# A change to a kernel

A Trainium2 kernel in raw Bass. Each change is traced through the code before it is run; then its result is given, and at the end why.

## The inputs

From the reference program:

~~~python
kernel_name = 'mk_prb_d1_jaxref_r4_8826d1'
_drawn_inputs = setup_inputs
def setup_inputs(seed: int=0):
    np.random.seed(seed)
    _w = jnp.asarray
    def _L0_attn_setup():
        import jax, jax.numpy as jnp
        import numpy as np
        DT_RANK = 64
        D_STATE = 16
        DIM_INNER = 256
        IN_FEATURES = 256
        def _combine(c1, c2):
            a1, b1 = c1
            a2, b2 = c2
            return (a1 * a2, a2 * b1 + b2)
        key = jax.random.key(seed)
        ks = jax.random.split(key, 4)
        B, L = (4, 512)
        x = jax.random.normal(ks[0], (B, L, IN_FEATURES), dtype=jnp.float32)
        W_deltaBC = jax.random.normal(ks[1], (DT_RANK + 2 * D_STATE, IN_FEATURES), dtype=jnp.float32) / np.sqrt(IN_FEATURES)
        W_dt = jax.random.normal(ks[2], (DIM_INNER, DT_RANK), dtype=jnp.float32) / np.sqrt(DT_RANK)
        b_dt = jax.random.normal(ks[3], (DIM_INNER,), dtype=jnp.float32) * 0.01
        A_log = jnp.log(jnp.tile(jnp.arange(1, D_STATE + 1, dtype=jnp.float32), (DIM_INNER, 1)))
        D_param = jnp.ones((DIM_INNER,), dtype=jnp.float32)
        return {'x': x, 'W_deltaBC': W_deltaBC, 'W_dt': W_dt, 'b_dt': b_dt, 'A_log': A_log, 'D_param': D_param}
    _L0_attn_in = _L0_attn_setup()
    def _L0_ffn_setup():
        import jax, jax.numpy as jnp
        import numpy as np
        B, S, H, E, K, F = (4, 512, 256, 8, 128, 1024)
        key = jax.random.key(seed)
        k0, k1, k2, k3 = jax.random.split(key, 4)
        sc = lambda d: 1.0 / np.sqrt(d).astype(np.float32)
        return {'x': jax.random.normal(k0, (B, S, H), jnp.float32), 'Wg': jax.random.normal(k1, (E, H), jnp.float32) * sc(H), 'W1': jax.random.normal(k2, (E, H, F), jnp.float32) * sc(H), 'b1': jnp.zeros((E, F), jnp.float32), 'W2': jax.random.normal(k3, (E, F, H), jnp.float32) * sc(F), 'b2': jnp.zeros((E, H), jnp.float32)}
    _L0_ffn_in = _L0_ffn_setup()
    _d = {'L0_attn_x': _L0_attn_in['x'], 'L0_attn_W_deltaBC': _L0_attn_in['W_deltaBC'], 'L0_attn_W_dt': _L0_attn_in['W_dt'], 'L0_attn_b_dt': _L0_attn_in['b_dt'], 'L0_attn_A_log': _L0_attn_in['A_log'], 'L0_attn_D_param': _L0_attn_in['D_param'], 'L0_ffn_Wg': _L0_ffn_in['Wg'], 'L0_ffn_W1': _L0_ffn_in['W1'], 'L0_ffn_b1': _L0_ffn_in['b1'], 'L0_ffn_W2': _L0_ffn_in['W2'], 'L0_ffn_b2': _L0_ffn_in['b2']}
    _x0 = _d['L0_attn_x']
    _d['L0_attn_x'] = jax.random.normal(jax.random.fold_in(jax.random.key(seed), 1), (32, 512, 256), dtype=_x0.dtype)
    del _x0
    return _d
def setup_inputs(seed=0):
    import zlib
    import numpy as np
    out = dict(_drawn_inputs(seed))
    spreads = {'L0_attn_D_param': (1.0, 0.2), 'L0_ffn_b1': (0.0, 0.8), 'L0_ffn_b2': (0.0, 0.764)}
    factors = {'L0_attn_b_dt': 8.0}
    for name, (base, spread) in spreads.items():
        noise = np.random.default_rng([zlib.crc32(name.encode()), seed]).standard_normal(out[name].shape)
        drawn = base * np.exp(spread * noise) if base else spread * noise
        out[name] = jnp.asarray(drawn.astype(out[name].dtype))
    for name, factor in factors.items():
        out[name] = (out[name] * factor).astype(out[name].dtype)
    return out
~~~

## The kernel

This version passes the check below. Parts that the changes do not touch are left out, as marked.

~~~python
import numpy as np
import concourse.bass as bass
from concourse import mybir
from contextlib import ExitStack
F32 = mybir.dt.float32
BF16 = mybir.dt.bfloat16
F32R = mybir.dt.float32r
U32 = mybir.dt.uint32
I32 = mybir.dt.int32
ALU = mybir.AluOpType
ACT = mybir.ActivationFunctionType
AX = mybir.AxisListType
P = 128
NB, T, D = 32, 512, 256
R, N = 64, 16
# ... lines 16 to 21 stand in the diff
SLOTS = 4
STEPS = N // SLOTS
BODY = 4
BU = BODY * SLOTS
NJ = NB // BODY
NU = NB * SLOTS
LATE = 6
EPS = 1e-5
GATE = 4
ROWS = 2 * GATE
EARLY = {NB: (0,), NB + 1: (1,), NB + 2: (2,), NB + 3: (3,), NB + 6: (4,), NB + 7: (5,)}
LEAD = 6
def wait(eng, sem, value):
    if not (isinstance(value, int) and value <= 0):
        eng.wait_ge(sem, value)
def there(index, count):
    return not isinstance(index, int) or 0 <= index < count
def build(nc, x, wdbc, wdt, bdt, alog, dpar, wg, w1, b1, w2, b2, out):
    ctx = ExitStack()
    with ctx:
        def sb(name, shape, dt=F32):
            return ctx.enter_context(nc.sbuf_tensor(name, shape, dt))
        def bank(name):
            return ctx.enter_context(nc.psum_tensor(name, [P, 512], F32))
# ... lines 46 to 52 stand in the diff
        xn_tiles = xn_rows.rearrange("(b c p) d -> b p c d", p=P, c=TC)
        w1_tiles = w1.rearrange("e (c p) f -> e p c f", p=P)
        w2_tiles = w2.rearrange("e (c p) d -> e p c d", p=P)
        ident = sb("ident", [P, P])
        pick = sb("pick", [3 * 2 * N, 2 * N], BF16)
# ... lines 58 to 69 stand in the diff
        w2_sb = sb("w2_sb", [P, 2, FC, D])
        decay = sb("decay", [P, 2, STEPS, HC, T])
        xnt = sb("xnt", [P, 2, HC, T])
        xr = sb("xr", [P, TC, D])
        delta = sb("delta", [P, 2, HC, T])
        du = sb("du", [P, 2, HC, T])
        skip = sb("skip", [P, HC, T])
        c_all = sb("c_all", [P, 2, STEPS, T])
        prod = sb("prod", [P, 4, HC, T])
# ... lines 79 to 89 stand in the diff
        hid = sb("hid", [P, 2, FC, UT])
        og = sb("og", [P, 2, UB, D])
        idx_all = sb("idx_all", [P, 2 * P], U32)
        gate_all = sb("gate_all", [P, 2 * P])
# ... lines 94 to 96 left out
        xtr = delta[:, :, :, :]
        hflat = hid[:, :, :, :].rearrange("p a f t -> p (a f t)")
        at = [0]
        def small(*shape):
            n = int(np.prod(shape))
            at[0] += n
            t = hflat[:, at[0] - n:at[0]]
            return t.rearrange("p (a b) -> p a b", a=shape[0]) if len(shape) == 2 else t.rearrange(
                "p (a b c) -> p a b c", a=shape[0], b=shape[1])
        probs = small(TC, NB, E)
        stats, mv = small(4, TC, 6), small(4, TC, 2)
# ... lines 108 to 116 stand in the diff
        row_f = sb("row_f", [P, 2])
        b2_f = prod[0:E, 1, 0, 0:D]
        b2_hi, b2_mid, b2_lo = (prod[0:E, 1, 1, i * D // 2:(i + 1) * D // 2].bitcast(BF16) for i in range(3))
        bank_b = bank("bank_b")
        bank_t = bank("bank_t")
        bank_x = ctx.enter_context(nc.psum_tensor("bank_x", [P, 2, HC * T], F32))
        bank_lw = ctx.enter_context(nc.psum_tensor("bank_l", [P, 2, T], F32))
        bank_l = [bank_lw[:, 0, :], bank_lw[:, 1, :]]
        tr_banks = [bank_lw[:, :, :], bank_x[:, 0].rearrange("p (c t) -> p c t", c=HC)]
        lg_banks = [bank_x[:, 1, 0:T], bank_x[:, 1, T:2 * T]]
        params_in = sem("params_in")
        b1_in = sem("b1_in")
        ident_made = sem("ident_made")
        pick_made = sem("pick_made")
# ... lines 131 to 137 stand in the diff
        b2_moved = sem("b2_moved")
        x_in = [sem(f"x_in{i}") for i in range(4)]
        resid_out = [sem(f"resid_out{i}") for i in range(2)]
        rows_out = [sem(f"rows_out{i}") for i in range(4)]
# ... lines 142 to 144 left out
        rstd_done = sem("rstd_done")
        shift_done = sem("shift_done")
        xn_done = sem("xn_done")
        last_chunk = sem("last_chunk")
# ... lines 149 to 155 stand in the diff
        lexp_done = sem("lexp_done")
        lnorm = sem("lnorm")
        probs_done = sem("probs_done")
        probs_tr = sem("probs_tr")
        work_in = sem("work_in")
        round_op = sem("round_op")
        picks = sem("picks")
        picks_tr = sem("picks_tr")
        picks_done = sem("picks_done")
# ... lines 165 to 179 stand in the diff
        delta_done = sem("delta_done")
        du_done = sem("du_done")
# ... lines 182 to 188 stand in the diff
        prod_done = sem("prod_done")
        sum_done = sem("sum_done")
        y_tr = sem("y_tr")
        yrow_done = sem("yrow_done")
# ... lines 193 to 205 left out
        def expert_of(u):
            return u // 8 % E
        def through(emit, count):
            for j in range(count + 1):
# ... lines 210 to 212 left out
        def _(sp):
            def held(sem, value):
                wait(sp, sem, value)
            def load_w1(e, par, free):
                held(up_done, free)
                sp.dma_start(w1_sb[:, par], w1_tiles[e]).then_inc(w1_in[par], 16)
# ... lines 219 to 224 stand in the diff
                    if b == HALF + ROWS:
                        load_w1(0, 0, 0)
                    if there(b, NB):
                        held(xn_done, b - 3)
                        held(last_chunk, b - 3)
                        sp.dma_start(xin[:, r % 4], x_tiles[b]).then_inc(x_in[r % 4], 16)
                    if there(b - 3, NB):
# ... lines 232 to 241 stand in the diff
            load_w2(0, 0, 0)
            def load_rows(b):
                held(rows_out[b % 4], (b // 4 + 1) * 16)
                held(xr_tr, (b - 2) * HC)
                sp.dma_start(xr[:], xn_tiles[b]).then_inc(xr_in, 16)
            load_rows(2)
            def residual(part):
                rows = slice(part * UB, part * UB + UB)
# ... lines 250 to 277 stand in the diff
                for k in range(BU):
                    m, sl = k // SLOTS, k % SLOTS
                    u, b = j * BU + k, j * BODY + m
                    if not there(b, NB):
# ... lines 282 to 293 stand in the diff
                        continue
                    if j == 0:
                        for part in (0, 1):
                            residual(HALF // UB + 2 * m + part)
                    if m == 0:
                        load_w1((j * 2 + 1) % E, 1, j * BU * 4)
                        load_w2((j * 2 + 1) % E, 1, j * BU)
                    if m == 2 and there(j + 1, NJ):
                        load_w1((j * 2 + 2) % E, 0, (j * BU + BU // 2) * 4)
                        load_w2((j * 2 + 2) % E, 0, j * BU + BU // 2)
            through(main, NJ)
            held(y_added, 16 * NB)
            for par in range(2):
                for i in range(UB):
                    held(scattered[par][i], 16 * NU // 2)
        @block.gpsimd
        def _(pool):
            nc.gpsimd.memset(ident[:], 0.0).then_inc(ident_made, 1)
            nc.gpsimd.memset(neg_half[:], -0.5).then_inc(consts_set, 1)
            pool.wait_ge(ident_made, 1)
            nc.gpsimd.affine_select(out=ident[:], in_=ident[:], compare_op=ALU.not_equal, fill=1.0, base=0,
# ... lines 315 to 317 left out
            for part in range(3):
                pool.wait_ge(pick_made, part + 1)
                nc.gpsimd.affine_select(out=pick[:], in_=pick[:], compare_op=ALU.not_equal, fill=1.0,
                                        base=-32 * part, pattern=[[-1, 2 * N]],
# ... lines 322 to 333 left out
                        wait(pool, xn_tr, b - 4)
                        pool.wait_ge(rstd_done, b)
                        nc.gpsimd.tensor_scalar(xno[:, i4, c], xin[:, i4, c], rstd[:, i4, c:c + 1], shift[:, i4, c:c + 1],
                                                ALU.mult, ALU.add).then_inc(last_chunk, 1)
# ... lines 338 to 352 stand in the diff
                for i in range(UB):
                    pool.indirect_dma_start(
                        out=ex[:, u % 2, i], out_offset=None, in_=xn_rows,
                        in_offset=bass.IndirectOffsetOnAxis(ap=idx_all[:, u * UB + i:u * UB + i + 1], axis=0),
                    ).then_inc(gathered[u % 2], 16)
            def take_delta(nb, par):
                pool.wait_ge(sp_step, nb * 2)
                nc.gpsimd.tensor_tensor(delta[:, par], delta[:, par], zabs[:], ALU.add).then_inc(delta_done, 1)
            def take_du(nb, par, loaded):
# ... lines 362 to 371 stand in the diff
            y_before = {}
            def main(j):
                for k in range(BU):
                    m, sl = k // SLOTS, k % SLOTS
# ... lines 376 to 380 left out
                    for i in range(STEPS):
                        n = sl * STEPS + i
                        s = b * N + n
                        if there(b, NB):
                            pool.wait_ge(prod_done, s + 1)
                            if n == 0:
                                pool.wait_ge(skip_done, b + 1)
                                wait(pool, y_tr, b * 2 - 2)
                                first = skip[:]
                            else:
                                pool.wait_ge(sum_done, s)
                                first = ysum[:, m % 2]
                            nc.gpsimd.tensor_tensor(ysum[:, m % 2], first, prod[:, i], ALU.add).then_inc(sum_done, 1)
                        if sl == 3 and i == 0 and there(b, NB) and there(b + 1, NB):
# ... lines 395 to 404 stand in the diff
                        if i in (1, 2) and there(u - 2, NU):
                            w, c = u - 2, i - 1
                            pool.wait_ge(og_done, w * UB + UB)
                            wait(pool, scattered[w % 2][c], w // 2 * 16)
# ... lines 409 to 421 left out
                                pool.wait_ge(scattered[last[-1] % 2][y % UB], (last[-1] // 2 + 1) * 16)
                            y_before[y] = True
                            pool.dma_start(out_tiles[y], yrow[:], accum_op=ALU.add).then_inc(y_added, 16)
# ... lines 425 to 432 stand in the diff
            def rows(q):
                for r in range(ROWS):
                    b = q * ROWS + r
                    g, gq = q * 2 + r // GATE, r // GATE % 2
                    if b == 5:
                        act.wait_ge(params_in, 16 * 7)
                        nc.scalar.activation(a_sb[:], a_sb[:], ACT.Exp).then_inc(a_exp, 1)
                    if b == HALF + ROWS + 4:
                        act.wait_ge(probs_tr, 1)
                        nc.scalar.copy(work[:, 0], bank_b[:]).then_inc(work_in, 1)
# ... lines 443 to 451 left out
                    if there(b - 2, NB):
                        par = r % 2
                        act.wait_ge(xn_tr, b - 1)
                        if b in (4, 5):
# ... lines 456 to 482 stand in the diff
                wait(act, du_done, nb - 2)
                wait(act, decay_done, (nb - 2) * 2 * N)
                nc.scalar.activation(zabs[:, dt], bank_t[:], ACT.Abs, bias=bdt_sb[:, dt:dt + 1]).then_inc(z_taken, 1)
                nc.scalar.activation(delta[:, par, dt], bank_t[:], ACT.Relu, bias=bdt_sb[:, dt:dt + 1]).then_inc(z_taken, 1)
# ... lines 487 to 492 left out
            def skip_term(par, loaded, used):
                act.wait_ge(xnt_in[par], loaded)
                wait(act, sum_done, used)
                for dt in range(HC):
                    i = nc.scalar.activation(skip[:, dt], xnt[:, par, dt], ACT.Copy, scale=dpar_sb[:, dt:dt + 1])
                i.then_inc(skip_done, 1)
            def decays(par, dpar_, sl, free, nb, steps):
                act.wait_ge(delta_done, nb)
                wait(act, scan_done, free)
                for i in steps:
                    n = sl * STEPS + i
                    for dt in range(HC):
                        nc.scalar.activation(decay[:, par, i, dt, 1:T], delta[:, dpar_, dt, 1:T], ACT.Exp,
                                             scale=a_sb[:, dt, n:n + 1]).then_inc(decay_done, 1)
# ... lines 507 to 512 left out
                                         ACT.Gelu_apprx_tanh, bias=b1_all[:, expert_of(u) * FC + f:expert_of(u) * FC + f + 1]).then_inc(gelu_done, 1)
            def take_xr(b, par, dt):
                act.wait_ge(xr_tr, (b - 2) * HC + dt + 1)
# ... lines 516 to 522 stand in the diff
                wait(act, up_done, used)
                nc.scalar.copy(ext[:, k % 2], bank_t[:].rearrange("p (c t) -> p c t", c=HC)).then_inc(ext_done, 1)
            act.wait_ge(probs_tr, 2)
            nc.scalar.copy(work[:, 1], bank_l[1][:]).then_inc(work_in, 1)
# ... lines 527 to 540 stand in the diff
            def main(j):
                for k in range(BU):
                    m, sl = k // SLOTS, k % SLOTS
# ... lines 544 to 554 left out
                    for pair in range(FC // 2):
# ... lines 556 to 561 left out
                        if pair == 1 and sl == 3 and there(b, NB) and there(b + 1, NB):
                            skip_term((m + 1) % 2, (j * 2 + (m + 1) // 2 + 1) * 16, b * N + 1)
# ... lines 564 to 569 left out
                    if sl == 3 and there(u, NU):
                        decays(k % 2, m % 2, sl, u * 4 - 4, b + 1, range(STEPS - 1, STEPS))
                    if there(u + 1, NU):
                        nd = ((k + 1) // SLOTS) % 2
                        decays((k + 1) % 2, nd, (sl + 1) % SLOTS, u * 4, b + (2 if sl == 3 else 1),
                               range(STEPS - 1 if sl == 2 else STEPS))
# ... lines 576 to 585 stand in the diff
                    if sl != 2 and there(u + 1, NU):
                        nc.scalar.activation(warm[:], bdt_sb[:, 0:1], ACT.Gelu_apprx_tanh)
            through(main, NJ)
# ... lines 589 to 595 stand in the diff
            dve.wait_ge(row_made, 2)
            nc.vector.tensor_copy(row_f[:, 0:1], row_i[:, 1:2]).then_inc(row_made, 1)
            dve.wait_ge(row_made, 3)
            nc.vector.tensor_scalar(row_f[:, 1:2], row_f[:, 0:1], float(HALF * T), None, ALU.add).then_inc(row_made, 1)
# ... lines 600 to 611 left out
            def parameters():
                dve.wait_ge(params_in, 16 * 7)
                nc.vector.tensor_copy(b2_hi, b2_f).then_inc(b2_step, 1)
                dve.wait_ge(b2_step, 1)
                nc.vector.tensor_tensor(b2_f, b2_f, b2_hi, ALU.subtract).then_inc(b2_step, 1)
                dve.wait_ge(b2_step, 2)
                nc.vector.tensor_copy(b2_mid, b2_f).then_inc(b2_step, 1)
                dve.wait_ge(b2_step, 3)
# ... lines 620 to 629 stand in the diff
                    i4 = r % 4
                    g, gp = q * 2 + r // GATE, (r // GATE + 1) % 2
                    gq = 1 - gp
# ... lines 633 to 642 stand in the diff
                    if second:
                        dve.wait_ge(lexp_done, g - 1)
                        nc.vector.reduce_sum(lsum[:, gq], lexp[:, gq], axis=AX.X).then_inc(lnorm, 1)
# ... lines 646 to 649 left out
                    if first:
                        dve.wait_ge(lmax_done, g - 1)
                        nc.vector.tensor_tensor(lsh[:, gq], lg, lmax[:, gq].unsqueeze(2).broadcast_to([P, TC * GATE, E]),
                                                ALU.subtract).then_inc(lsh_done, 1)
# ... lines 654 to 666 left out
                    if second:
                        dve.wait_ge(lnorm, g * 2 - 2)
                        nc.vector.tensor_tensor(probs[:, :, bass.ds(g * GATE - 2 * GATE, GATE), :],
                                                lexp[:, gq].rearrange("p (c b) e -> p c b e", c=TC),
                                                lrec[:, gq].rearrange("p (c b) -> p c b", c=TC).unsqueeze(3).broadcast_to([P, TC, GATE, E]),
# ... lines 672 to 681 left out
            def multiply_b(s, par, b):
                dve.wait_ge(b_ready, s + 1)
                dve.wait_ge(du_done, b + 1)
                wait(dve, prod_done, s - 1)
                nc.vector.tensor_tensor(bank_x[:, s % 2].rearrange("p (c t) -> p c t", c=HC), du[:, par],
                                        bank_b[:][:, None, :].broadcast_to([P, HC, T]), ALU.mult).then_inc(bx_done, 1)
# ... lines 688 to 691 left out
            def picks_out(half):
                dve.wait_ge(picks_tr, half + 1)
                for dst, part in ((idx_all, 0), (gate_all, 1)):
                    nc.vector.tensor_copy(dst[:, half * P:(half + 1) * P].rearrange("p (e b) -> p b e", e=E),
                                          bank_l[half][:, part * P:(part + 1) * P].rearrange("p (b e) -> p b e", e=E)
                                          ).then_inc(picks_done, 1)
            dve.wait_ge(a_exp, 1)
            nc.vector.tensor_scalar(a_sb[:], a_sb[:], -1.0, None, ALU.mult).then_inc(a_made, 1)
# ... lines 700 to 717 left out
            def main(j):
                for k in range(BU):
                    m, sl = k // SLOTS, k % SLOTS
# ... lines 721 to 724 left out
                    for i in range(STEPS):
                        n = sl * STEPS + i
                        s = b * N + n
# ... lines 728 to 731 left out
                        if there(s + 1, NB * N):
                            multiply_b(s + 1, par if n < N - 1 else 1 - par, b if n < N - 1 else b + 1)
# ... lines 734 to 737 left out
                        nc.vector.tensor_tensor(prod[:, i], bank_x[:, s % 2].rearrange("p (c t) -> p c t", c=HC),
                                                c_all[:, u % 2, i][:, None, :].broadcast_to([P, HC, T]),
# ... lines 740 to 742 left out
        def _(pe):
            pe.wait_ge(ident_made, 2)
            def probs_lines(half, bank_, groups):
                pe.wait_ge(probs_done, groups)
                for c in range(TC):
                    i = nc.tensor.transpose(bank_[:, c * P:(c + 1) * P],
                                            probs[:, c, half * HALF:(half + 1) * HALF, :].rearrange("p b e -> p (b e)"), ident[:])
                i.then_inc(probs_tr, 1)
            def rows(q):
                for r in range(ROWS):
                    b = q * ROWS + r
                    par = r % 2
                    if b == HALF + ROWS + 3:
                        probs_lines(0, bank_b, HALF // GATE)
                    if there(b, NB):
# ... lines 758 to 760 left out
                        for hc in range(HC):
                            for c in range(TC):
                                i = nc.tensor.transpose(tr_banks[par][:, hc, c * P:(c + 1) * P],
# ... lines 764 to 798 stand in the diff
                wait(pe, ext_done, taken)
                for i in range(UB):
                    for hc in range(HC):
                        o = nc.tensor.transpose(bank_t[:, hc * UT + i * K:hc * UT + (i + 1) * K],
                                                ex[:, k % 2, i, hc * P:(hc + 1) * P], ident[:])
                o.then_inc(ex_tr, 1)
            def turn_rows(b, dt):
                pe.wait_ge(xr_in, (b - 1) * 16)
                for c in range(TC):
                    o = nc.tensor.transpose(bank_t[:, c * P:(c + 1) * P], xr[:, c, dt * P:(dt + 1) * P], ident[:])
                o.then_inc(xr_tr, 1)
            def y_rows(par, half):
                for c in (2 * half, 2 * half + 1):
                    for dt in range(HC):
                        o = nc.tensor.transpose(bank_t[:, (c % 2) * D + dt * P:(c % 2) * D + (dt + 1) * P],
                                                ysum[:, par, dt, c * P:(c + 1) * P], ident[:])
                o.then_inc(y_tr, 1)
            def spread_b(s, n, par):
# ... lines 817 to 832 stand in the diff
            pe.wait_ge(work_in, 2)
            def picks_lines(half):
                pe.wait_ge(picks, half + 1)
# ... lines 836 to 842 stand in the diff
            picks_lines(1)
            def main(j):
                for k in range(BU):
                    m, sl = k // SLOTS, k % SLOTS
                    u, b = j * BU + k, j * BODY + m
                    e2, le2 = k // 8, ((k - 1) // 8) % 2
                    for q in range(2 * STEPS):
                        s = u * STEPS + q // 2
                        n = sl * STEPS + q // 2
# ... lines 852 to 858 stand in the diff
                            expand(b + 2, 1)
                        if q == 0 and sl == 3 and there(b - 1, NB):
                            pe.wait_ge(sum_done, b * N)
                            y_rows((m - 1) % 2, 0)
# ... lines 863 to 878 stand in the diff
                                pe.wait_ge(yrow_done, b * 2 - 1)
                            if sl == 0 and there(b - 2, NB):
                                pe.wait_ge(yrow_done, b * 2 - 2)
                            chosen_columns(k + 1, (j * 8 + (k + 1) // 2 + 1) * 32, u + 1)
                        if q < 4 and there(u, NU):
# ... lines 884 to 897 left out
                            for f in (2 * q, 2 * q + 1):
                                for hc in range(HC):
                                    i = nc.tensor.matmul(bank_l[(q + k) % 2][:, (f % 2) * UT:(f % 2 + 1) * UT],
                                                         w1_sb[:, e2, hc, f * P:(f + 1) * P], ext[:, k % 2, hc],
                                                         start=(hc == 0), stop=(hc == HC - 1))
# ... lines 903 to 919 left out
                            if q == 7:
                                i.then_inc(down_done, 1)
                        if q == LATE:
# ... lines 923 to 930 stand in the diff
                                if not there(u + 1, NU):
                                    pe.wait_ge(yrow_done, b * 2 - 1)
                                y_rows((m - 1) % 2, 1)
            through(main, NJ)
_NAMES = ["x", "wdbc", "wdt", "bdt", "alog", "dpar", "wg", "w1", "b1", "w2", "b2"]
def kernel(**inputs):
# ... lines 937 to 939 left out
    laid = {
        "x": g["L0_attn_x"],
        "wdbc": g["L0_attn_W_deltaBC"].T,
        "wdt": g["L0_attn_W_dt"].T,
        "bdt": g["L0_attn_b_dt"].reshape(HC, P).T,
        "alog": g["L0_attn_A_log"].reshape(HC, P, N).transpose(1, 0, 2),
        "dpar": g["L0_attn_D_param"].reshape(HC, P).T,
        "wg": g["L0_ffn_Wg"].T,
        "w1": g["L0_ffn_W1"],
        "b1": g["L0_ffn_b1"].reshape(E, FC, P).transpose(2, 0, 1).reshape(P, E * FC),
        "w2": g["L0_ffn_W2"],
        "b2": g["L0_ffn_b2"],
# ... lines 952 to 954 left out
    for name in _NAMES:
        a = np.ascontiguousarray(laid[name])
        arrays[f"in_{name}"] = a
        args.append(nc.dram_tensor(f"in_{name}", a.shape, mybir.dt.from_np(a.dtype), kind="ExternalInput").ap())
    out = nc.dram_tensor("out_0", (NB, T, D), F32, kind="ExternalOutput").ap()
# ... lines 960 to 962 left out
~~~

## The check

Each version is built for the chip and then run in the instruction-level simulator with its race detector on. The run must end, and the outputs must be finite and agree with the reference within bounds. A version can fail by a data race, a semaphore race, a deadlock, NaN or inf, wrong values, a read of memory that it has not written, or a refusal by the build. The simulator fills memory that was never written with NaN and refuses most reads of bytes that still belong to an earlier tile.

## Change 1, to the kernel above

~~~diff
--- before.py
+++ after.py
@@ -16,6 +16,9 @@
 E, K, F = 8, 128, 1024
 TC, HC, FC = T // P, D // P, F // P
 BC = R + 2 * N
+PJ = E + BC
+SPLIT = P // N
+NG = NB // SPLIT
 HALF = NB // 2
 UB = 2
 UT = UB * K
@@ -46,7 +49,8 @@
         def sem(name):
             return ctx.enter_context(nc.semaphore(name))
         xn_rows = nc.dram_tensor("xn_rows", [NB * T, D], F32, kind="Internal").ap()
-        c_rows = nc.dram_tensor("c_rows", [NB, N, T], F32, kind="Internal").ap()
+        bc_rows = nc.dram_tensor("bc_rows", [NB, BC, T], F32, kind="Internal").ap()
+        b_rows = nc.dram_tensor("b_rows", [3, NB * N, T], BF16, kind="Internal").ap()
         x_tiles = x.rearrange("b (c p) d -> b p c d", p=P)
         out_rows = out.rearrange("b t d -> (b t) d")
         out_tiles = out.rearrange("b (c p) d -> b p c d", p=P)
@@ -58,12 +62,11 @@
         ones3 = sb("ones3", [3, P], BF16)
         neg_half = sb("neg_half", [P, TC])
         warm = sb("warm", [P, 1])
-        wdbc_sb = sb("wdbc_sb", [P, HC, BC])
+        wpj_sb = sb("wpj_sb", [P, HC, PJ])
         wdt_sb = sb("wdt_sb", [R, D])
         bdt_sb = sb("bdt_sb", [P, HC])
         a_sb = sb("a_sb", [P, HC, N])
         dpar_sb = sb("dpar_sb", [P, HC])
-        wg_sb = sb("wg_sb", [P, HC, E])
         b1_all = sb("b1_all", [P, E * FC])
         b2_all = sb("b2_all", [3, E * D], BF16)
         w1_sb = sb("w1_sb", [P, 2, HC, F])
@@ -79,11 +82,8 @@
         ysum = sb("ysum", [P, 2, HC, T])
         zabs = sb("zabs", [P, HC, T])
         yrow = sb("yrow", [P, TC, D])
-        bc_all = sb("bc_all", [BC, T])
-        bc_hi = sb("bc_hi", [P, T], BF16)
-        bc_mid = sb("bc_mid", [P, T], BF16)
-        bc_lo = sb("bc_lo", [P, T], BF16)
-        bc_rest = sb("bc_rest", [P, T])
+        rank = sb("rank", [R, T])
+        b_parts = sb("b_parts", [P, 3, 2, T], BF16)
         bcs = sb("bcs", [3 * 2 * N, 2, T], BF16)
         ex = sb("ex", [P, 2, UB, D])
         ext = sb("ext", [P, 2, HC, UT])
@@ -108,9 +108,9 @@
         lsh, lexp = small(2, TC * GATE, E), small(2, TC * GATE, E)
         vare, rstd, shift = (small(4, TC) for _ in range(3))
         lmax, lsum, lrec = (small(2, TC * GATE) for _ in range(3))
-        wg_wide = small(HC * GATE, GATE * E)
-        lgt = small(1, T)[0:GATE * E, 0]
         work = prod[:, 0, :, :]
+        proj = prod[0:PJ, 2:4, :, :].rearrange("p a b t -> p (a b) t")
+        b_whole = ysum[:, :, :, :].rearrange("p a b t -> p (a b) t")
         vals, idx_f = small(2, K), small(2, K)
         idx_u = small(2, K).bitcast(U32)
         row_i = sb("row_i", [P, 2], I32)
@@ -131,7 +131,7 @@
         row_made = sem("row_made")
         consts_set = sem("consts_set")
         zero_set = sem("zero_set")
-        wide_set = sem("wide_set")
+        stack_set = sem("stack_set")
         a_exp = sem("a_exp")
         a_made = sem("a_made")
         b2_step = sem("b2_step")
@@ -149,7 +149,8 @@
         xn_tr = sem("xn_tr")
         xnt_done = sem("xnt_done")
         logits_done = sem("logits_done")
-        lgt_done = sem("lgt_done")
+        proj_done = sem("proj_done")
+        proj_out = [sem(f"proj_out{i}") for i in range(4)]
         lg_tr = sem("lg_tr")
         lmax_done = sem("lmax_done")
         lsh_done = sem("lsh_done")
@@ -165,15 +166,13 @@
         xnt_in = [sem(f"xnt_in{i}") for i in range(2)]
         xr_in = sem("xr_in")
         xr_tr = sem("xr_tr")
-        bc_proj = sem("bc_proj")
         hi_done = sem("hi_done")
-        all_done = sem("all_done")
         rest_done = sem("rest_done")
         mid_done = sem("mid_done")
         lo_done = sem("lo_done")
-        hi_moved = sem("hi_moved")
-        lo_moved = sem("lo_moved")
-        mid_moved = sem("mid_moved")
+        parts_out = [sem(f"parts_out{i}") for i in range(2)]
+        rank_in = sem("rank_in")
+        b_in = [sem(f"b_in{i}") for i in range(2)]
         z_done = sem("z_done")
         z_taken = sem("z_taken")
         sp_step = sem("sp_step")
@@ -182,7 +181,6 @@
         skip_done = sem("skip_done")
         decay_done = sem("decay_done")
         b_ready = sem("b_ready")
-        c_out = sem("c_out")
         c_in = [sem(f"c_in{i}") for i in range(2)]
         bx_done = sem("bx_done")
         scan_done = sem("scan_done")
@@ -219,6 +217,26 @@
             def load_w2(e, par, free):
                 held(down_done, free)
                 sp.dma_start(w2_sb[:, par], w2_tiles[e]).then_inc(w2_in[par], 16)
+            def store_proj(b):
+                held(proj_done, b + 1)
+                sp.dma_start(bc_rows[b], proj[E:PJ, b % 4]).then_inc(proj_out[b % 4], 16)
+                sp.dma_start(b_whole[b % SPLIT * N:b % SPLIT * N + N, b // SPLIT],
+                             proj[E + R:E + R + N, b % 4]).then_inc(proj_out[b % 4], 16)
+            def store_parts(g):
+                for part, done in enumerate((hi_done, mid_done, lo_done)):
+                    held(done, g + 1)
+                    sp.dma_start(b_rows[part, g * P:(g + 1) * P, :], b_parts[:, part, g % 2]).then_inc(parts_out[g % 2], 16)
+            def load_b(nb, par, used):
+                g = (nb - 1) // SPLIT
+                held(parts_out[g % 2], (g // 2 + 1) * 48)
+                held(b_ready, used)
+                held(stack_set, 1)
+                for part in range(3):
+                    sp.dma_start(bcs[2 * N * part:2 * N * part + N, par],
+                                 b_rows[part, nb * N - N:nb * N, :]).then_inc(b_in[par], 16)
+            def load_rank(nb):
+                held(z_done, nb * 2 - 2)
+                sp.dma_start(rank[:], bc_rows[nb - 1, 0:R, :]).then_inc(rank_in, 16)
             def rows(q):
                 for r in range(ROWS):
                     b = q * ROWS + r
@@ -232,10 +250,17 @@
                         held(xn_done, b - 2)
                         held(last_chunk, b - 2)
                         sp.dma_start(xn_tiles[b - 3], xno[:, (r - 3) % 4]).then_inc(rows_out[(r - 3) % 4], 16)
+                    if there(b - 6, NB):
+                        store_proj(b - 6)
                     if b in (4, 5):
                         held(xnt_done, b * 2 - 6)
                         sp.dma_start(xnt[:, b - 4], xtr[:, b - 4]).then_inc(xnt_in[b - 4], 16)
             through(rows, NB // ROWS)
+            for r in range(4):
+                held(proj_out[r], 32 * NB // 4)
+            load_rank(1)
+            store_parts(0)
+            load_b(1, 0, 0)
             held(b2_step, 5)
             for row, part in enumerate((b2_hi, b2_mid, b2_lo)):
                 sp.dma_start(b2_all[row:row + 1, :].rearrange("p (e d) -> p e d", e=E), part).then_inc(b2_moved, 16)
@@ -250,28 +275,14 @@
                 sp.dma_start(out[rows], x[rows]).then_inc(resid_out[part * UB // HALF], 16)
             for part in range(4):
                 residual(part)
-            def move_high(nb, par, used):
-                held(all_done, nb)
-                sp.dma_start(c_rows[nb - 1], bc_all[BC - N:BC, :]).then_inc(c_out, 16)
-                held(hi_done, nb)
-                held(b_ready, used)
-                sp.dma_start(bcs[0:32, par], bc_hi[64:96, :]).then_inc(hi_moved, 16)
-            def move_mid(nb, par):
-                held(mid_done, nb)
-                sp.dma_start(bcs[32:64, par], bc_mid[64:96, :]).then_inc(mid_moved, 16)
-            def move_low(nb, par):
-                held(lo_done, nb)
-                sp.dma_start(bcs[64:96, par], bc_lo[64:96, :]).then_inc(lo_moved, 16)
             def load_c(u):
-                held(c_out, (u // SLOTS + 1) * 16)
                 held(prod_done, (u - 1) * STEPS)
                 first = u % SLOTS * STEPS
-                sp.dma_start(c_all[:, u % 2], c_rows[u // SLOTS:u // SLOTS + 1, first:first + STEPS, :]
+                sp.dma_start(c_all[:, u % 2], bc_rows[u // SLOTS:u // SLOTS + 1, R + N + first:R + N + first + STEPS, :]
                              .broadcast_to([P, STEPS, T])).then_inc(c_in[u % 2], 16)
-            move_high(1, 0, 0)
-            move_mid(1, 0)
-            move_low(1, 0)
             load_c(0)
+            for g in range(1, NG):
+                store_parts(g)
             for part in range(4, HALF // UB):
                 residual(part)
             def main(j):
@@ -282,12 +293,10 @@
                         continue
                     if there(u + 1, NU):
                         load_c(u + 1)
+                    if sl == 0 and there(b + 1, NB):
+                        load_rank(b + 2)
                     if sl == 1 and there(b + 1, NB):
-                        move_high(b + 2, (m + 1) % 2, b * N)
-                    if sl == 2 and there(b + 1, NB):
-                        move_mid(b + 2, (m + 1) % 2)
-                    if sl == 3 and there(b + 1, NB):
-                        move_low(b + 2, (m + 1) % 2)
+                        load_b(b + 2, (m + 1) % 2, b * N)
                     if sl == 2 and there(b + 3, NB):
                         load_rows(b + 3)
                     if sl != 0:
@@ -338,15 +347,13 @@
             through(rows, NB // ROWS)
             for r in range(4):
                 pool.wait_ge(rows_out[r], 16 * NB // 4)
-            def take_rest(nb):
-                pool.wait_ge(all_done, nb)
-                pool.wait_ge(hi_done, nb)
-                wait(pool, lo_done, nb - 1)
-                nc.gpsimd.tensor_tensor(bc_rest[0:BC, :], bc_all[:], bc_hi[0:BC, :], ALU.subtract).then_inc(rest_done, 1)
-            def take_lo(nb):
-                pool.wait_ge(mid_done, nb)
-                wait(pool, lo_moved, nb * 16 - 16)
-                nc.gpsimd.tensor_tensor(bc_lo[0:BC, :], bc_rest[0:BC, :], bc_mid[0:BC, :], ALU.subtract).then_inc(lo_done, 1)
+            def split_rest(g):
+                pool.wait_ge(hi_done, g + 1)
+                nc.gpsimd.tensor_tensor(b_whole[:, g], b_whole[:, g], b_parts[:, 0, g % 2], ALU.subtract).then_inc(rest_done, 1)
+            def split_lo(g):
+                pool.wait_ge(mid_done, g + 1)
+                wait(pool, parts_out[g % 2], g // 2 * 48)
+                nc.gpsimd.tensor_tensor(b_parts[:, 2, g % 2], b_whole[:, g], b_parts[:, 1, g % 2], ALU.subtract).then_inc(lo_done, 1)
             def gather(u):
                 wait(pool, ex_tr, u - 1)
                 pool.wait_ge(picks_done, 2 + u // 64 * 2)
@@ -362,10 +369,13 @@
                 pool.wait_ge(delta_done, nb)
                 pool.wait_ge(xnt_in[par], loaded)
                 nc.gpsimd.tensor_tensor(du[:, par], delta[:, par], xnt[:, par], ALU.mult).then_inc(du_done, 1)
-            take_rest(1)
-            take_lo(1)
+            split_rest(0)
+            split_lo(0)
             take_delta(1, 0)
             take_du(1, 0, 16)
+            for g in range(1, NG):
+                split_rest(g)
+                split_lo(g)
             pool.wait_ge(picks_done, 2)
             gather(0)
             gather(1)
@@ -395,10 +405,6 @@
                             take_delta(b + 2, (m + 1) % 2)
                             wait(pool, bx_done, b * N)
                             take_du(b + 2, (m + 1) % 2, (j * 2 + (m + 1) // 2 + 1) * 16)
-                        if sl == 1 and i == 0 and there(b, NB) and there(b + 1, NB):
-                            take_rest(b + 2)
-                        if sl == 2 and i == 1 and there(b, NB) and there(b + 1, NB):
-                            take_lo(b + 2)
                         if i == 0:
                             if there(u + 2, NU):
                                 gather(u + 2)
@@ -425,8 +431,8 @@
             through(main, NJ)
         @block.scalar
         def _(act):
-            for dst, src in ((wg_sb[:], wg.rearrange("(c p) e -> p c e", p=P)), (a_sb[:], alog), (b2_f, b2),
-                             (wdbc_sb[:], wdbc.rearrange("(c p) m -> p c m", p=P)), (wdt_sb[:], wdt),
+            for dst, src in ((wpj_sb[:, :, 0:E], wg.rearrange("(c p) e -> p c e", p=P)), (a_sb[:], alog), (b2_f, b2),
+                             (wpj_sb[:, :, E:PJ], wdbc.rearrange("(c p) m -> p c m", p=P)), (wdt_sb[:], wdt),
                              (bdt_sb[:], bdt), (dpar_sb[:], dpar)):
                 act.dma_start(dst, src).then_inc(params_in, 16)
             act.dma_start(b1_all[:], b1).then_inc(b1_in, 16)
@@ -456,27 +462,28 @@
                             act.wait_ge(xnt_in[par], 16)
                         wait(act, logits_done, b - 3)
                         nc.scalar.copy(xtr[:, par], tr_banks[par]).then_inc(xnt_done, 2)
+                    if there(b - 3, NB):
+                        act.wait_ge(logits_done, b - 2)
+                        wait(act, proj_out[(r - 3) % 4], (b - 3) // 4 * 32)
+                        wait(act, lg_tr, (b - 3) // GATE)
+                        nc.scalar.copy(proj[:, (r - 3) % 4], lg_banks[(r - 3) % 2][0:PJ, :]).then_inc(proj_done, 1)
                     if r % GATE == 1 and there(g - 2, NB // GATE):
                         act.wait_ge(lsh_done, g - 1)
                         nc.scalar.activation(lexp[:, gq], lsh[:, gq], ACT.Exp).then_inc(lexp_done, 1)
             through(rows, NB // ROWS)
-            def take_bc(nb):
-                act.wait_ge(bc_proj, nb)
-                wait(act, rest_done, nb - 1)
-                wait(act, z_done, nb * 2 - 2)
-                wait(act, c_out, nb * 16 - 16)
-                nc.scalar.copy(bc_all[:], bank_t[0:BC, :]).then_inc(all_done, 1)
-                wait(act, hi_moved, nb * 16 - 16)
-                nc.scalar.copy(bc_hi[0:BC, :], bank_t[0:BC, :]).then_inc(hi_done, 1)
+            def split_hi(g):
+                for r in range(4):
+                    act.wait_ge(proj_out[r], (g + 1) * SPLIT // 4 * 32)
+                wait(act, parts_out[g % 2], g // 2 * 48)
+                nc.scalar.copy(b_parts[:, 0, g % 2], b_whole[:, g]).then_inc(hi_done, 1)
+            def split_mid(g):
+                act.wait_ge(rest_done, g + 1)
+                wait(act, parts_out[g % 2], g // 2 * 48)
+                nc.scalar.copy(b_parts[:, 1, g % 2], b_whole[:, g]).then_inc(mid_done, 1)
             def take_yrow(half, taken, added):
                 act.wait_ge(y_tr, taken)
                 wait(act, y_added, added)
                 nc.scalar.copy(yrow[:, 2 * half:2 * half + 2], bank_t[:].rearrange("p (c d) -> p c d", c=2)).then_inc(yrow_done, 1)
-            def take_mid(nb):
-                act.wait_ge(rest_done, nb)
-                wait(act, mid_moved, nb * 16 - 16)
-                wait(act, lo_done, nb - 1)
-                nc.scalar.copy(bc_mid[0:BC, :], bc_rest[0:BC, :]).then_inc(mid_done, 1)
             def take_z(nb, par, dt):
                 act.wait_ge(z_done, nb * 2 - 1 + dt)
                 wait(act, delta_done, nb - 1)
@@ -516,7 +523,6 @@
                 if dt == 0:
                     act.wait_ge(du_done, b - 1)
                     act.wait_ge(skip_done, b - 1)
-                    act.wait_ge(bc_proj, b - 1)
                 nc.scalar.copy(xnt[:, par, dt], bank_t[:]).then_inc(xnt_in[par], 16 // HC)
             def take_ext(k, nu, used):
                 act.wait_ge(ex_tr, nu)
@@ -527,14 +533,17 @@
             act.wait_ge(a_made, 1)
             act.wait_ge(logits_done, NB)
             skip_term(0, 16, 0)
-            take_bc(1)
-            take_mid(1)
+            split_hi(0)
+            split_mid(0)
             for dt in range(HC):
                 take_z(1, 0, dt)
             softplus_exp(1)
             softplus_ln(1)
             act.wait_ge(zero_set, 1)
             decays(0, 0, 0, 0, 1, range(STEPS))
+            for g in range(1, NG):
+                split_hi(g)
+                split_mid(g)
             act.wait_ge(b1_in, 16)
             act.wait_ge(picks_done, 2)
             take_ext(0, 1, 0)
@@ -576,10 +585,7 @@
                     if there(b, NB) and there(b + 1, NB):
                         if sl == 2:
                             softplus_ln(b + 2)
-                        if sl == 0:
-                            take_bc(b + 2)
                         if sl == 1:
-                            take_mid(b + 2)
                             take_z(b + 2, (m + 1) % 2, 0)
                     if sl == 3 and there(b - 1, NB):
                         take_yrow(1, b * 2, b * 16 - 16)
@@ -589,7 +595,7 @@
         @block.vector
         def _(dve):
             nc.vector.memset(ones3[:], 1.0).then_inc(consts_set, 1)
-            nc.vector.memset(wg_wide, 0.0).then_inc(wide_set, 1)
+            nc.vector.memset(bcs[:], 0.0).then_inc(stack_set, 1)
             dve.wait_ge(row_made, 1)
             nc.vector.tensor_scalar(row_i[:, 1:2], row_i[:, 0:1], P - E, (T // E).bit_length() - 1, ALU.bitwise_and,
                                     ALU.logical_shift_left).then_inc(row_made, 1)
@@ -620,10 +626,6 @@
                 nc.vector.tensor_tensor(b2_f, b2_f, b2_mid, ALU.subtract).then_inc(b2_step, 1)
                 dve.wait_ge(b2_step, 4)
                 nc.vector.tensor_copy(b2_lo, b2_f).then_inc(b2_step, 1)
-                for hc in range(HC):
-                    for place in range(GATE):
-                        dve.wait_ge(wide_set, 1)
-                        nc.vector.tensor_copy(wg_wide[:, hc * GATE + place, place * E:(place + 1) * E], wg_sb[:, hc]).then_inc(wide_set, 1)
             def rows(q):
                 for r in range(ROWS):
                     b = q * ROWS + r
@@ -633,10 +635,6 @@
                     first = r % GATE == 1 and there(g - 2, NB // GATE)
                     second = r % GATE == 3 and there(g - 2, NB // GATE)
                     lg = bank_t[:, 0:TC * GATE * E].rearrange("p (a e) -> p a e", e=E)
-                    if r % GATE == 3 and there(g - 1, NB // GATE):
-                        dve.wait_ge(logits_done, g * GATE)
-                        wait(dve, lg_tr, g - 1)
-                        nc.vector.tensor_copy(lgt, lg_banks[gp][0:GATE * E, :]).then_inc(lgt_done, 1)
                     if first:
                         dve.wait_ge(lg_tr, g - 1)
                         nc.vector.reduce_max(lmax[:, gq], lg, axis=AX.X).then_inc(lmax_done, 1)
@@ -764,35 +762,28 @@
                                                         xno[:, r % 4, c, hc * P:(hc + 1) * P], ident[:])
                         i.then_inc(xn_tr, 1)
                     if there(b - 1, NB):
-                        pp, place = (r - 1) % 2, (r - 1) % GATE
-                        lg = lg_banks[(r - 1) // GATE % 2]
+                        pp = (r - 1) % 2
                         pe.wait_ge(xnt_done, b * 2)
-                        if place == 0:
-                            wait(pe, lgt_done, q * 2 + (r - 1) // GATE - 1)
+                        wait(pe, proj_done, b - 2)
                         if b == 1:
-                            pe.wait_ge(wide_set, 1 + HC * GATE)
+                            pe.wait_ge(params_in, 16 * 7)
                         for hc in range(HC):
-                            i = nc.tensor.matmul(lg[0:GATE * E, :], wg_wide[:, hc * GATE + place], xtr[:, pp, hc],
-                                                 start=(place == 0 and hc == 0), stop=(place == GATE - 1 and hc == HC - 1))
+                            i = nc.tensor.matmul(lg_banks[pp][0:PJ, :], wpj_sb[:, hc], xtr[:, pp, hc],
+                                                 start=(hc == 0), stop=(hc == HC - 1))
                         i.then_inc(logits_done, 1)
                     g = q * 2 + r // GATE
                     if r % GATE == 1 and there(g - 1, NB // GATE):
-                        pe.wait_ge(lgt_done, g)
+                        pe.wait_ge(proj_done, g * GATE)
                         wait(pe, lsh_done, g - 1)
                         for c in range(TC):
-                            i = nc.tensor.transpose(bank_t[:, c * GATE * E:(c + 1) * GATE * E], lgt[:, c * P:(c + 1) * P],
-                                                    ident[0:GATE * E, 0:GATE * E])
+                            for place in range(GATE):
+                                i = nc.tensor.transpose(bank_t[:, (c * GATE + place) * E:(c * GATE + place + 1) * E],
+                                                        proj[0:E, place, c * P:(c + 1) * P], ident[0:E, 0:E])
                         i.then_inc(lg_tr, 1)
             through(rows, NB // ROWS)
-            def project(nb, par, loaded):
-                pe.wait_ge(xnt_in[par], loaded)
-                for hc in range(HC):
-                    i = nc.tensor.matmul(bank_t[0:BC, :], wdbc_sb[:, hc], xnt[:, par, hc],
-                                         start=(hc == 0), stop=(hc == HC - 1))
-                i.then_inc(bc_proj, 1)
             def expand(nb, dt):
-                pe.wait_ge(all_done, nb)
-                nc.tensor.matmul(bank_t[:], wdt_sb[:, dt * P:(dt + 1) * P], bc_all[0:R, :],
+                pe.wait_ge(rank_in, nb * 16)
+                nc.tensor.matmul(bank_t[:], wdt_sb[:, dt * P:(dt + 1) * P], rank[:],
                                  start=True, stop=True).then_inc(z_done, 1)
             def chosen_columns(k, count, taken):
                 pe.wait_ge(gathered[k % 2], count)
@@ -817,16 +808,12 @@
                 wait(pe, bx_done, s)
                 nc.tensor.matmul(bank_b[:], pick[:, n:n + 1].broadcast_to([3 * 2 * N, P]), bcs[:, par],
                                  start=True, stop=True).then_inc(b_ready, 1)
-            def stack_whole(b):
-                pe.wait_ge(hi_moved, b * 16 + 16)
-                pe.wait_ge(mid_moved, b * 16 + 16)
-                pe.wait_ge(lo_moved, b * 16 + 16)
+            def stack_whole(par, count):
+                pe.wait_ge(b_in[par], count)
             pe.wait_ge(pick_made, 4)
             pe.wait_ge(consts_set, 2)
             pe.wait_ge(b2_moved, 16 * 3)
             probs_lines(1, bank_l[1], NB // GATE)
-            project(1, 0, 16)
-            pe.wait_ge(hi_done, 1)
             expand(1, 0)
             pe.wait_ge(z_taken, 2)
             expand(1, 1)
@@ -836,7 +823,7 @@
                 nc.tensor.transpose(bank_l[half][:, 0:P], idx_f[:, half], ident[:])
                 nc.tensor.transpose(bank_l[half][:, P:2 * P], vals[:, half], ident[:]).then_inc(picks_tr, 1)
             picks_lines(0)
-            stack_whole(0)
+            stack_whole(0, 48)
             spread_b(0, 0, 0)
             pe.wait_ge(z_taken, 4)
             chosen_columns(0, 32, 0)
@@ -852,7 +839,7 @@
                         if there(b, NB):
                             if q % 2 == 0 and there(s + 1, NB * N):
                                 if n == N - 1:
-                                    stack_whole(b + 1)
+                                    stack_whole((m + 1) % 2, (j * 2 + (m + 1) // 2 + 1) * 48)
                                 spread_b(s + 1, (n + 1) % N, m % 2 if n < N - 1 else (m + 1) % 2)
                         if q == 0 and sl == 2 and there(b, NB) and there(b + 1, NB):
                             pe.wait_ge(z_taken, b * 4 + 6)
@@ -863,16 +850,10 @@
                         if q == 1 and sl < HC and there(b, NB) and there(b + 2, NB):
                             if sl == 0:
                                 wait(pe, yrow_done, b * 2 - 2)
-                            if sl == 1:
-                                pe.wait_ge(all_done, b + 2)
-                                pe.wait_ge(hi_done, b + 2)
                             turn_rows(b + 2, sl)
                         if q == 3 and there(u + 1, NU):
                             if sl < HC and there(b, NB) and there(b + 2, NB):
                                 pe.wait_ge(xnt_in[m % 2], (b // 2 + 1) * 16 + (sl + 1) * 16 // HC)
-                            if sl == 1 and there(b + 1, NB):
-                                pe.wait_ge(all_done, b + 2)
-                                pe.wait_ge(hi_done, b + 2)
                             if sl == 2 and there(b + 1, NB):
                                 pe.wait_ge(z_taken, b * 4 + 8)
                             if sl == 3 and there(b - 1, NB):
@@ -923,8 +904,6 @@
                             if there(u + 1, NU):
                                 pe.wait_ge(ext_done, u + 2)
                             if there(u, NU) and there(b + 1, NB):
-                                if sl == 0:
-                                    project(b + 2, (m + 1) % 2, (j * 2 + (m + 1) // 2 + 1) * 16)
                                 if sl == 1:
                                     expand(b + 2, 0)
                             if sl == 3 and there(b - 1, NB):
~~~

### Trace

1. Hunks in order.
- Constants PJ=104, SPLIT=8, NG=4.
- DRAM: `bc_rows` [32,96,512] and `b_rows` [3,512,512] replace `c_rows`.
- SBUF: `wpj_sb`, `rank`, `b_parts` replace `wdbc_sb`, `wg_sb`, `bc_*`. `proj` aliases `prod[0:104,2:4]`; `b_whole` aliases `ysum`.
- Semaphores: `stack_set`, `proj_done`, `proj_out[4]`, `parts_out[2]`, `rank_in`, `b_in[2]` come in. Eight go out, `all_done` and `c_out` among them.
- SP: `store_proj`, `store_parts`, `load_b`, `load_rank`; `load_c` loses its `c_out` wait.
- Pool and Act: per-group splits of B before main; Act copies `lg_banks` to `proj`.
- DVE: memset of `bcs`; `wg_wide` and `lgt` copies dropped.
- PE: one 104-row matmul per tile, 16 small transposes per group, `project` removed.

2. Space. The printed tiles come to 7204 (ident to b2_all), 32768 (w1, w2), 32768 (decay), 8192+4096+8192+8192+4096 (xnt, xr, delta, du, skip), 32768 (c_all, prod), 16384 (ysum, zabs, yrow), 2048 (rank), 6144 (b_parts), 2048 (bcs), 8192 (ex, ext), 16384 (hid), 4096 (og) and 2064, so 195636 bytes. The Trainium skill's SBUF page leaves about 208 KiB, 212992 bytes. Growth is 9024-8000=1024. Lines 94 to 96 are left out; even one extra 16 KiB tile there would give 212020.

3. Layout of the fused projection. Rows 0:8 are logits, 8:72 rank, 72:88 B, 88:104 C. `bc_rows` takes `proj[E:PJ]`, so rank is 0:64, B 64:80, C 80:96; `load_c` starts at R+N=80. `b_whole` takes 72:88. The matmul output [104,512] is one bank, and `wpj_sb[:, hc]` is [128,104]. Its two column ranges are among the seven `params_in` DMAs; PE waits 112 at b=1. Operands are legal.

4. Could PE overwrite a logits bank that Act still reads? At iteration b PE writes tile b-1 into `lg_banks[(r-1)%2]`; the previous user is tile b-3, and `wait(pe, proj_done, b - 2)` covers tiles 0 to b-3. At b=3 that is 1 (tile 0), at b=32 it is 30 (tile 29). Each lg bank is 512 fp32, a whole bank, so the other bank's traffic does not collide.

5. Slots of `proj`. Act at b writes slot (b-3)%4. At b=7 (tile 4, slot 0) it waits `proj_out[0]`>=32 and `lg_tr`>=1, covering both stores of tile 0 and the transposes of group 0. At b=34 (tile 31) it waits 224 and 7. `proj_out` gets 32 per use, and both DMAs must land. A later use is stored only after Act has seen the earlier total, so `split_hi` waits of 64, 128, 192, 256 cannot be met by later increments.

6. Does the transposes' wait make a cycle? PE at b=5 waits `proj_done`>=4, produced by Act at b=6. Act at 6 needs `xn_tr`>=5 (PE iteration 4) and `logits_done`>=4 (PE iteration 4), both earlier. Act at 7 needs `logits_done`>=5, emitted in PE iteration 5 ahead of the transposes, and `lg_tr`>=1, emitted after Act 6. At b=33 PE waits 32, made by Act at 34 from `logits_done`>=32 of PE iteration 32. SP at b waits `proj_done` b-5, from Act iteration b-3, which needs no x later than that iteration. No cycle. The trips run to b=39, so `store_proj` reaches tile 31 at b=37.

7. Transposed layout. Columns (c*4+place)*8+e equal the old c*32+place*8+e. Input [8,128] with ident [8,8] gives [128,8]. `lsh_done`>=g-1 guards `bank_t` reuse.

8. Aliases. `b2_f` and its parts lie in `prod[:,1]`, `work` in `prod[:,0]`; `proj` is in 2:4. DVE's first write of `prod[:,2]` follows `c_all` data, which SP loads only after all `proj_out` reach 256; PE's reads of `proj` were followed by `lg_tr`, which DVE waited for. `ysum` as `b_whole`: Pool writes `ysum` in main after its own `split_lo(3)`, which waited `mid_done`>=4, after Act's last read. Unseen aliases in 94 to 96 cannot be judged.

9. The splits. hi on Act, rest on Pool after `hi_done`, mid on Act after `rest_done`, lo on Pool after `mid_done`. Group 2 reuses slot 0: `split_hi(2)` waits `parts_out[0]`>=48, meaning all three stores of group 0, lo included, so Pool's reads are done too. Group 2's stores come only after `hi_done`>=3, hence after that 48; Pool's and Act's repeated waits at 48 are unambiguous. Tile b at partitions 16(b%8) maps to `b_rows` row 16b+n, which `load_b(nb)` reads as nb*16-16. SP waits the full `parts_out` count first, as the Trainium skill's DMA page asks for a DMA that reads an earlier DMA's output.

10. Startup order. SP: `load_rank(1)`, `store_parts(0)`, `load_b(1)`, b2 moves, later `load_c(0)`, `store_parts(1..3)`. Act's splits of group 0 need only `logits_done` 32, `proj_out` and Pool. PE's `b2_moved` wait follows SP's group 0 work, which needs no PE result past the rows. Act's group 1 comes after `decays`, needing `delta_done` 1 from Pool, which precedes Pool's group 1. It all drains.

11. Is the upper half of each `bcs` block written? `load_b` fills 16 of 32 rows, yet the matmul reads all 96. The memset of `bcs[:]` zeroes them, and `held(stack_set, 1)` orders it before the loads; PE comes after `b_in`. `pick` column n<16 selects rows n, 32+n, 64+n. NaN is closed.

12. Main counts. At b=0, sl=1, `load_b(2,1,0)`; PE at n=15 waits `b_in[1]`>=48. For b=4 (j=1,m=0) it waits `b_in[1]`>=3*48, tiles 1, 3, 5. Reuse at used=b*16 covers all spreads of tile b-1. `load_rank(b+2)` waits `z_done`>=2b+2, both expansions of tile b; PE then waits `rank_in`>=16(b+2). Last is b=30, loading tile 31, `rank_in` 512.

13. Removed waits. `bank_t` at sl=0 LATE now has only `chosen_columns`, closed by `ext_done`>=u+2. `turn_rows(.,1)` at sl=1 q=1 comes after that. `expand(b+2,0)` at sl=1 LATE again follows `ext_done`. The second expansion follows `z_taken` b*4+6, and q=3 waits b*4+8. Dropping `bc_proj` from `take_xr` is right, since PE no longer reads `xnt`; `du_done` and `skip_done` remain.

14. `bank_x[:,1]` going from Act reads to DVE writes: `proj_done` 32, store, `proj_out`, the load chain to `b_in`, then `b_ready`, which DVE awaits. Before `expand(1,0)`, `probs_lines(1, ..., 8)` already follows DVE's last read of `bank_t`.

15. Weighing: no fault is found. The riskiest new access is the half-loaded `bcs` stack, closed by the memset with `held(stack_set, 1)`; next is `proj` reuse, closed by `wait(act, lg_tr, (b-3) // GATE)` and `proj_out`. The forecast is a pass, with some doubt left for the unseen aliases.

Verdict before the run: it passes the check (chance of passing: 88 in 100).

### Result

The version deadlocked.

~~~text
DeadlockException: Deadlock detected!
simulate(): machine quiescent with 9 timeline(s) still parked — deadlock:
  Core 0: ACT waits for PE, PE waits for SP, SP waits for ACT.
  Core 0: ACT is stuck at I-6056 (TensorCopy, kernel.py:532): probs_tr (Sem143) is 1 and must be >= 2. PE I-17940 (Matmult, kernel.py:746) would add 1, but comes 4 instructions after I-17936, where PE is stuck.
  Core 0: PE is stuck at I-17936 (EventSemaphore, just before kernel.py:746): b2_moved (Sem111) is 0 and must be >= 48. SP I-354 (DMACopy, kernel.py:266) would add 16, but comes 7 instructions after I-343, where SP is stuck; 2 more instructions would add to it.
  Core 0: SP is stuck at I-343 (DMACopy, kernel.py:228): hi_done (Sem153) is 0 and must be >= 1. ACT I-6066 (TensorCopy, kernel.py:478) would add 1, but comes 6 instructions after I-6056, where ACT is stuck; 3 more instructions would add to it.
  Core 0: DVE is stuck at I-11923 (EventSemaphore, just before kernel.py:612): work_in (Sem144) is 1 and must be >= 2. ACT I-6056 (TensorCopy, kernel.py:532) would add 1, but ACT is stuck at it.
  Core 0: PL is stuck at I-1316 (TensorTensor, kernel.py:352): hi_done (Sem153) is 0 and must be >= 1. ACT I-6066 (TensorCopy, kernel.py:478) would add 1, but comes 6 instructions after I-6056, where ACT is stuck; 3 more instructions would add to it.
~~~

## Trying a fix

The message shows a ring. ACT at I-6056 needs `probs_tr` 2; PE stops before those transposes with `b2_moved` 0 of 48; SP stops at I-343 with `hi_done` 0 of 1. SP's program runs `store_parts(0)` and `load_b(1, 0, 0)` before the three `b2_all` moves, each worth 16. PE runs `pe.wait_ge(b2_moved, 16 * 3)` before `probs_lines(1, bank_l[1], NB // GATE)`, and ACT waits for that second `probs_tr` before `split_hi(0)`, which raises `hi_done`. The inserted `store_parts(0)` closed the ring; DVE and Pool only follow. A repair can let SP issue the b2 moves without the splits. Moving the two blocking calls below them does this, and `stack_whole(0, 48)` comes later in PE. The later `store_parts(g)` calls already follow the moves.

~~~diff
--- before.py
+++ after.py
@@ -260,9 +260,9 @@
                 held(proj_out[r], 32 * NB // 4)
             load_rank(1)
-            store_parts(0)
-            load_b(1, 0, 0)
             held(b2_step, 5)
             for row, part in enumerate((b2_hi, b2_mid, b2_lo)):
                 sp.dma_start(b2_all[row:row + 1, :].rearrange("p (e d) -> p e d", e=E), part).then_inc(b2_moved, 16)
+            store_parts(0)
+            load_b(1, 0, 0)
             load_w2(0, 0, 0)
             def load_rows(b):
~~~

SP can now reach `b2_moved` 48, so PE emits the second `probs_tr`, ACT reaches `split_hi(0)`, and SP's later wait for `hi_done` is met. The move adds no count or space, and group 0 is still stored before `load_b(1, 0, 0)` and before groups 1 to 3. The remaining risk is a fault that the deadlock hid, mainly a left-out alias over `ysum` or `prod`, or a main-loop hazard. A pass is the likelier outcome. Chance of passing: 84 in 100.

The patched version passed the check.

The pass confirms that the ring is gone and that no second fault lay behind it under this check; the patched version was not run on a chip. The patch cures the fault and keeps the whole change. It gives up only that group 0's store and reload now queue behind `held(b2_step, 5)` and the three moves. PE's `b2_moved` wait could likely go below `probs_lines(1, ...)` instead; that was not run.

## Why change 1 failed

The rule comes from the message: an increment that "comes N instructions after" the place where its own engine is stuck cannot arrive, so no timing avoids the ring. Before the change SP issued the `b2_all` moves directly after its rows, ahead of any wait on ACT's later work. A chip would be harmed too (not run there): the Trainium skill's page on debugging hangs names an unsatisfiable set of semaphore waits as a cause.

The trace in hindsight. Step 10 went wrong. It says that SP's group 0 work "needs no PE result past the rows" and that "Act's splits of group 0 need only `logits_done` 32, `proj_out` and Pool". Both leave out a wait ahead of `split_hi(0)` in ACT's queue, the printed and unchanged `act.wait_ge(probs_tr, 2)`.

Step 10 had noted that PE's `b2_moved` wait follows group 0. Asking what PE does after that wait would have led to `probs_lines(1, ...)`. Step 15's forecast falls with step 10.

Step 11 holds, but it orders only the memset, the loads and PE's reads of `bcs`; it does not show that SP reaches those loads. The patched version leaves that ordering as it was.

To carry over. When a change puts a new cross-engine wait ahead of existing instructions or DMAs on an engine's queue, walk every wait that stands before the producer on its own queue, and check that none depends, directly or through another engine, on the work now held back.
